# Pre-norm transformer block: splat attention followed by a gated feed-forward network

A Trainium2 kernel in raw Bass, and a series of changes to it. Each change is traced through the code, then its result is given.

The kernel walks 64 units (batch, stage, chunk) of 16 key tiles each, so 1024 ticks. Scalar exponentiates the scores held in the ring `ps_scores`, tensor accumulates them against the values in `ps_pv`, and vector copies each finished unit into one of two `o_raw` slots, inverts the denominators and multiplies. Sync stores every unit but the last into `attn_kept`; the last goes from `o_raw` straight into `attn`. Projections and feed-forward steps are side work that lay_side_work places on ticks, and the layer norms are set around them, with `ps_step` as the bank for preparation steps. Each engine walks the tick tables in order, and counted semaphores order the engines and the DMAs.

## The inputs

The reference program's inputs, by name, type and shape:

~~~text
L0_attn_x: float32 [4, 2048, 256]
L0_attn_splat_centers: float32 [16, 16, 16]
L0_attn_splat_deltas: float32 [16, 16, 16]
L0_attn_splat_log_scales: float32 [16, 16]
L0_attn_splat_log_amplitudes: float32 [16, 16]
L0_attn_movement_scale: float32 []
L0_attn_temperature: float32 []
L0_attn_qkv_w: float32 [768, 256]
L0_attn_out_w: float32 [256, 256]
L0_ffn_W_r: float32 [256, 256]
L0_ffn_W_k: float32 [256, 256]
L0_ffn_W_v: float32 [256, 256]
L0_ffn_mu_r: float32 [256]
L0_ffn_mu_k: float32 [256]
~~~

## The kernel

This version passes the check below. Parts that the changes do not touch are left out, as marked.

~~~python
from contextlib import ExitStack
import concourse.bass as bass
from concourse import mybir
ALU = mybir.AluOpType
ACT = mybir.ActivationFunctionType
AX = mybir.AxisListType
F32 = mybir.dt.float32
F32R = mybir.dt.float32r
I32 = mybir.dt.int32
P = 128
S = 16
HEADS = 4
CHUNK = 512
NB = 4
NC = 4
KT = 16
TT = 4
HALVES = 2
STAGES = 4
UNITS = NB * STAGES * NC
TICKS = UNITS * KT
RING = 3
PROB_SLOTS = 3
SAFE_BOUND = 60.0
LN_EPS = 1e-5
RSQRT_SEED = 0x5F3759DF
NEWTON = 3
LN_STEPS = 4 + 4 + 3 + 4 * NEWTON + 4
TERMS = 3
SHIFT_ROW = TERMS * S
ROWS = SHIFT_ROW + 1
PREP_STEPS = ("turn0", "turn1", "k0", "q0", "value0", "dist_k0", "dist_q0", "k1", "q1", "value1", "dist_k1", "dist_q1")
LATE_STEPS = ("turn0", "turn1", "k1", "q1", "dist_k1", "dist_q1")
FFN_STEPS = ("out0", "out1", "turn0", "turn1", "r0", "r1", "k0", "k1", "v0", "v1")
FFN_GAP = {"turn0": 6, "r0": 4, "v0": 4}
LATE_GAP = {"dist_k1": 2}
PIECES_PER_TICK = 0.61
SIDE_TICKS = TICKS + 40
EVENT_TICKS = SIDE_TICKS + 16
def unit_order():
    order = []
    for b in range(NB):
        for s in range(STAGES):
            if b == NB - 1 and s >= 2:
                continue
            order += [(b, s, i) for i in range(NC)]
    for i in range(NC):
        order += [(NB - 1, 2, i), (NB - 1, 3, i)]
    return order
UNIT = unit_order()
UNIT_OF = {which: u for u, which in enumerate(UNIT)}
FIRST_UNIT = {(b, s): min(UNIT_OF[b, s, i] for i in range(NC)) for b in range(NB) for s in range(STAGES)}
FINAL_UNIT = {(b, s): max(UNIT_OF[b, s, i] for i in range(NC)) for b in range(NB) for s in range(STAGES)}
FINISH = ("ffn", NB - 1, NC - 1)
def steps_of(task):
    return {"late": LATE_STEPS, "prep": PREP_STEPS, "ffn": FFN_STEPS}[task[0]]
def lay_side_work():
# ... lines 58 to 63 left out
    def due(state):
        tasks, at = state[:2]
        if at == len(tasks):
            return EVENT_TICKS
        kind, b, i = tasks[at]
        if kind == "ffn":
            return KT * (max(UNIT_OF[b, s, i] for s in range(STAGES)) + 12)
        return KT * FIRST_UNIT[b, 2 if kind == "late" else 0] - 30 * (NC - i) - 60
    credit = 0.0
    for tick in range(2, SIDE_TICKS):
        credit = min(credit + (PIECES_PER_TICK if tick < TICKS - 3 * KT else 1.0), 2.0)
        if credit < 1.0:
            continue
        for kind in sorted(("ffn", "prep"), key=lambda kind: (-state[kind][3], due(state[kind]))):
            tasks, at, step, part, ready = state[kind]
            if at == len(tasks):
                continue
            task = tasks[at]
            steps = steps_of(task)
            name = steps[step]
# ... lines 84 to 109 left out
PIECE, SPAN, STEP_NO, PREPS, FFNS = lay_side_work()
PREP_NO = {task: n for n, task in enumerate(PREPS)}
FFN_NO = {task: n for n, task in enumerate(FFNS + [FINISH])}
SIDE_STEPS = len(STEP_NO)
def halves_of(task):
    return (1,) if task[0] == "late" else (0, 1)
def begin(task, name):
    return SPAN[task, name][0]
def end(task, name):
    return SPAN[task, name][1]
def beside(placed):
# ... lines 121 to 124 left out
    return found
def stage_tick(b, s):
    before = (b, s - 2) if s >= 2 else (b - 1, s + 2)
    tick = KT * (FINAL_UNIT[before] + 1) + 2 if before in FINAL_UNIT else 1
    if b or s >= 2:
        tick = max([tick] + [end(("prep" if b else "late", b, i), f"dist_q{s // 2}") + 9 for i in range(NC)])
    if b:
        tick = max(tick, end(("prep", b, NC - 1), "value1") + 3)
    assert tick < KT * FIRST_UNIT[b, s] - 8, (b, s, tick)
    return tick
def max_tick(b, s):
    tick = KT * (FIRST_UNIT[b, s] - 1) + 8
    while any(first < tick <= last for first, last in SPAN.values()):
        tick += 1
    return tick
LATER_STAGES = [(b, s) for b in range(NB) for s in range(STAGES) if (b, s) != (0, 0)]
STAGE_NO = {which: n for n, which in enumerate(sorted(FIRST_UNIT, key=FIRST_UNIT.get))}
STAGE_AT = beside((stage_tick(b, s), (b, s)) for b, s in sorted(LATER_STAGES, key=FIRST_UNIT.get))
MAX_AT = beside((max_tick(b, s), (b, s)) for b, s in LATER_STAGES)
QUERIES_AT = beside((max_tick(*UNIT[u][:2]) if u == FIRST_UNIT[UNIT[u][:2]] else KT * (u - 1) + 1, u) for u in range(1, UNITS))
LEAVE_AT = beside((KT * (u + 1) + 1, u) for u in range(UNITS - 1))
EVICT_AT = beside((last, which) for which, (first, last) in SPAN.items())
X_AT = beside((max(begin(task, "turn0") - 18, 0), task) for task in PREPS)
PREP_LN_AT = beside((max(begin(task, "turn0") - (8, 6, 5, 3)[part], 0), (task, part)) for task in PREPS for part in range(4))
DIST_AT = beside((end(task, f"dist_q{half}"), (task, half)) for task in PREPS for half in halves_of(task))
V_AT = beside((end(task, "value1") + 2, task) for task in PREPS if task[0] == "prep")
FFN_AT = beside((begin(task, "out0") - 5, task) for task in FFNS)
FFN_LN_AT = beside((end(task, "out1") + 1 + part, (task, part)) for task in FFNS for part in range(4))
MIX_AT = beside((end(task, "turn1") + (1, 1, 2, 3)[part], (task, part)) for task in FFNS for part in range(4))
GATE_AT = beside((end(task, "r1") + 2, task) for task in FFNS)
OPEN_AT = beside((end(task, "r1") + (4, 4, 5, 6, 7)[part], (task, part)) for task in FFNS for part in range(5))
DONE_AT = beside((end(task, "v1") + 1, task) for task in FFNS)
class Count:
    def __init__(self, before):
        self.before, self.steps = before, 0
    def step(self):
        self.steps += 1
        return 1
    def total(self):
        return self.before + self.steps
def preln_block(nc, x, qkv_wT, out_wT, r_wT, k_wT, v_wT, cen_hds, del_hds, cen_hsd, del_hsd,
                log_scales, log_amps, movement, temperature, mu_r, mu_k, ident_in, headmask_in, out):
    D = x.shape[2]
    T = x.shape[1]
    assert x.shape == (NB, NC * CHUNK, HALVES * P)
    with ExitStack() as ctx:
        def sb(name, shape, dt=F32):
            return ctx.enter_context(nc.sbuf_tensor(name, shape, dt))
        def sem(name):
            return ctx.enter_context(nc.semaphore(name))
# ... lines 175 to 194 left out
        flag = sb("flag", [1, 1], I32)
        k_aug = sb("k_aug", [P, 2, 2, T], F32R)
        q_aug = sb("q_aug", [P, 2, 2, CHUNK], F32R)
        vals = sb("vals", [P, 2, KT, HEADS, 32])
        probs = sb("probs", [P, PROB_SLOTS, HEADS, CHUNK])
        o_raw = sb("o_raw", [P, 2, CHUNK])
        den_all = sb("den_all", [P, CHUNK])
        x_prep = sb("x_prep", [P, TT, D])
        h_prep = sb("h_prep", [P, TT, D])
        h_t = sb("h_t", [P, HALVES, CHUNK])
        qk = sb("qk", [P, 2, CHUNK])
        qk_sq = sb("qk_sq", [P, 2, CHUNK])
        weight = sb("weight", [P, 2, CHUNK])
# ... lines 208 to 227 left out
        ps_scores = ctx.enter_context(nc.psum_tensor("ps_scores", [P, RING, 2, CHUNK], F32))
        ps_pv = ctx.enter_context(nc.psum_tensor("ps_pv", [P, CHUNK], F32))
        ps_step = ctx.enter_context(nc.psum_tensor("ps_step", [P, CHUNK], F32))
        ps_setup = ps_scores[:, RING - 1, 1, :]
        q_parts = nc.dram_tensor("q_parts", [NB, D, TERMS, T], F32, kind="Internal").ap()
        k_parts = nc.dram_tensor("k_parts", [NB, D, TERMS, T], F32, kind="Internal").ap()
        v_kept = nc.dram_tensor("v_kept", [NB, T, D], F32, kind="Internal").ap()
        attn_kept = nc.dram_tensor("attn_kept", [NB, D, T], F32, kind="Internal").ap()
        shift_rows = nc.dram_tensor("shift_rows", [NB, HALVES * P // S, T], F32, kind="Internal").ap()
        consts_loaded = sem("consts_loaded")
        setup_act = sem("setup_act")
        setup_dve = sem("setup_dve")
        setup_pe = sem("setup_pe")
        ones_set = sem("ones_set")
        first_turned = sem("first_turned")
        first_copied = sem("first_copied")
# ... lines 244 to 258 left out
        k_loaded = [sem("k_loaded_even"), sem("k_loaded_odd")]
        v_loaded = [sem("v_loaded_even"), sem("v_loaded_odd")]
        scores_ready = sem("scores_ready")
        probs_ready = sem("probs_ready")
        pv_done = sem("pv_done")
        pv_free = sem("pv_free")
        den_inverted = sem("den_inverted")
        den_spread = sem("den_spread")
        scaled = sem("scaled")
        attn_stored = [sem("attn_stored_even"), sem("attn_stored_odd")]
        attn_loaded = sem("attn_loaded")
        x_ffn_loaded = [sem("x_ffn_loaded_even"), sem("x_ffn_loaded_odd")]
        ffn_ln = sem("ffn_ln")
        mix_steps = sem("mix_steps")
        k_squared = sem("k_squared")
        gate_exp = sem("gate_exp")
        gate_steps = sem("gate_steps")
# ... lines 276 to 280 left out
        MIX = 9
        GATE = 6
        MAX_TILES = KT * (HEADS * NC + 1)
        MAX_FREED = KT * (HEADS * (NC + 1) + 1)
        LOADS_Q = 16 * 4
        LOADS_K = 16 * 2
        LOADS_V = 16 * KT
        PARTS = 16 * 4
        ATTN = 16 * 4
        def q_count(u):
            return LOADS_Q * (u // 2 + 1)
        def stage_count(b, s):
            return 2 * b + s // 2 + 1
        def k_count(b, s):
            return LOADS_K * (stage_count(b, s) + (NC - 1 if s % 2 == 0 else 0))
        def v_count(b, s):
            return LOADS_V * stage_count(b, s)
# ... lines 298 to 306 left out
        def stored_count(task, half):
            return PARTS * (split_count(task, half, 0) // 4)
        def dist_pair_no(task, half):
            return split_count(task, half, 0) // 4
        def square_no(task, name):
            return 2 * (dist_pair_no(task, int(name[-1])) - NC) + (name[-2] == "q")
# ... lines 313 to 317 left out
        def step_no(task, name):
            if task == FINISH:
                return SIDE_STEPS + FFN_STEPS.index(name)
            return STEP_NO[task, name]
        def ln_before(task):
            return LN_STEPS * (NC + PREP_NO[task])
        def x_rows_of(what, b, i):
            return what[b, i * CHUNK:(i + 1) * CHUNK, :].rearrange("(n p) d -> p n d", p=P)
        block = ctx.enter_context(nc.Block())
        @block.sync
        def _(sp):
# ... lines 329 to 347 left out
            def parts_count(b, s, i):
                return stored_count(("prep" if b else "late", b, i), s // 2) + PARTS
            def attn_units(b, i):
                return max(UNIT_OF[b, s, i] for s in range(STAGES))
            def store_parts(b, i, half, split_total):
                rows = slice(half * P, (half + 1) * P)
                at = slice(i * CHUNK, (i + 1) * CHUNK)
                sp.wait_ge(split_steps, split_total - 2)
                sp.dma_start(out=k_parts[b, rows, 0:2, at], in_=parts[:, 0, 0:1, :].bitcast(F32).broadcast_to([P, 2, CHUNK])).then_inc(parts_stored, 16)
                sp.dma_start(out=k_parts[b, rows, 2:3, at], in_=parts[:, 0, 1:2, :].bitcast(F32)).then_inc(parts_stored, 16)
                sp.wait_ge(split_steps, split_total)
                sp.dma_start(out=q_parts[b, rows, 0:2, at], in_=parts[:, 1, :, :].bitcast(F32)).then_inc(parts_stored, 16)
                sp.dma_start(out=q_parts[b, rows, 2:3, at], in_=parts[:, 1, 0:1, :].bitcast(F32)).then_inc(parts_stored, 16)
            def aug_rows(dram, b, s, at, e):
                half, odd = s // 2, s % 2
                rows = dram[b, half * P:(half + 1) * P, :, at]
                return rows.rearrange("(a e s) j t -> e (s j) a t", a=2, s=S)[2 * e + odd]
            def load_k(b, s, at):
                for e in range(2):
                    sp.dma_start(out=k_aug[64 * e:64 * e + SHIFT_ROW, s % 2, :, at].bitcast(F32), in_=aug_rows(k_parts, b, s, at, e)
                                 ).then_inc(k_loaded[s % 2], 16)
            def load_q(u):
                b, s, i = UNIT[u]
                at = slice(i * CHUNK, (i + 1) * CHUNK)
                for e in range(2):
                    sp.dma_start(out=q_aug[64 * e:64 * e + SHIFT_ROW, u % 2, :, :].bitcast(F32), in_=aug_rows(q_parts, b, s, at, e)
                                 ).then_inc(q_loaded[u % 2], 16)
                    heads = shift_rows[b, 8 * (s // 2):8 * (s // 2) + 8, at].rearrange("(a e) t -> e a t", a=2)[2 * e + s % 2]
                    sp.dma_start(out=q_aug[64 * e + SHIFT_ROW:64 * e + ROWS, u % 2, :, :].bitcast(F32), in_=heads.unsqueeze(0)
                                 ).then_inc(q_loaded[u % 2], 16)
            def load_v(b, s):
                half, odd = s // 2, s % 2
                for kt in range(KT):
                    rows = v_kept[b, kt * P:(kt + 1) * P, half * P:(half + 1) * P]
                    rows = rows.rearrange("p (c e d) -> p c e d", e=2, d=S)[:, :, odd, :]
                    sp.dma_start(out=vals[:, odd, kt, :, S * odd:S * odd + S], in_=rows).then_inc(v_loaded[odd], 16)
            def max_pass(b, s, u):
                sp.wait_ge(k_loaded[s % 2], k_count(b, s))
                stage = STAGE_NO[b, s]
                half, odd = s // 2, s % 2
                for qt in range(KT):
                    if u >= 2:
                        sp.wait_ge(scores_ready, 2 * KT * (u - 1))
                    sp.wait_ge(max_mm, MAX_TILES * stage + (HEADS * NC + 1) * qt + 1)
                    for e in range(2):
                        sp.dma_start(out=q_aug[64 * e:64 * e + SHIFT_ROW, u % 2, :, 0:P].bitcast(F32),
                                     in_=aug_rows(q_parts, b, s, slice(qt * P, (qt + 1) * P), e)).then_inc(max_q_loaded, 16)
                    sp.wait_ge(max_free, MAX_FREED * stage + (HEADS * (NC + 1) + 1) * (qt + 1) + 1)
                    heads = shift_rows[b, 8 * half:8 * half + 8, qt * P:(qt + 1) * P].rearrange("(c e) t -> e c t", e=2)[odd]
                    sp.dma_start(out=heads, in_=max_rows[:, :].bitcast(F32)).then_inc(max_stored, 16)
                    sp.wait_ge(max_stored, 16 * (KT * stage + qt + 1))
            sp.dma_start(out=x_prep[:, :, :], in_=x_rows_of(x, 0, 0)).then_inc(x_loaded, 16)
            for to, of in consts:
                sp.dma_start(out=to, in_=of).then_inc(consts_loaded, 16)
            sp.wait_ge(setup_dve, SETUP_SHIFT)
            for b in range(NB):
                for half in range(HALVES):
                    heads = shift_rows[b, 8 * half:8 * half + 8, :].rearrange("h (i t) -> h i t", t=CHUNK)
                    sp.dma_start(out=heads, in_=parts[0:P:S, half, 0:1, :].bitcast(F32).broadcast_to([P // S, NC, CHUNK])).then_inc(shifts_stored, 16)
            sp.wait_ge(setup_dve, SETUP_STEPS)
            unsafe = sp.value_load(flag[0:1, 0:1], min_val=0, max_val=1)
            for i in range(NC):
# ... lines 410 to 415 left out
                sp.wait_ge(parts_stored, PARTS * (i + 1))
                sp.wait_ge(ones_set, 4)
                load_k(0, 0, slice(i * CHUNK, (i + 1) * CHUNK))
            sp.wait_ge(shifts_stored, 16 * NB * HALVES)
            with sp.If(unsafe == 1):
                max_pass(0, 0, 0)
            load_q(0)
            sp.wait_ge(v_stored, 16 * NC)
            load_v(0, 0)
            def store_attn(u):
                b, s, i = UNIT[u]
                half, odd = s // 2, s % 2
                sp.wait_ge(scaled, u + 1)
                for c in range(HEADS):
                    row = half * P + 32 * c + S * odd
                    sp.dma_start(out=attn_kept[b, row:row + S, i * CHUNK:(i + 1) * CHUNK],
                                 in_=o_raw[32 * c + S * odd:32 * c + S * odd + S, u % 2, :]).then_inc(attn_stored[u % 2], 16)
            for tick in range(EVENT_TICKS):
                for task in X_AT.get(tick, ()):
                    sp.wait_ge(prep_ln, ln_before(task))
                    sp.dma_start(out=x_prep[:, :, :], in_=x_rows_of(x, *task[1:])).then_inc(x_loaded, 16)
                for u in LEAVE_AT.get(tick - 6, ()):
                    store_attn(u)
                for task, half in DIST_AT.get(tick - 6, ()):
                    store_parts(task[1], task[2], half, split_count(task, half, 0) + 4)
                for task in V_AT.get(tick, ()):
                    sp.wait_ge(step_free, STEP_NO[task, "value1"] + 1)
                    sp.dma_start(out=x_rows_of(v_kept, *task[1:]), in_=v_rows[:, :, :]).then_inc(v_stored, 16)
                for b, s in STAGE_AT.get(tick, ()):
# ... lines 445 to 464 left out
                for task in FFN_AT.get(tick, ()):
                    n = FFN_NO[task]
                    b, i = task[1:]
                    if n >= 2:
                        sp.wait_ge(gate_steps, GATE * (n - 1))
                    sp.dma_start(out=x_ffn[:, n % 2, :, :], in_=x_rows_of(x, b, i)).then_inc(x_ffn_loaded[n % 2], 16)
                    for odd in range(2):
                        sp.wait_ge(attn_stored[odd], ATTN * ((attn_units(b, i) - odd) // 2 + 1))
                    if n:
                        sp.wait_ge(step_mm, STEP_NO[FFNS[n - 1], "out1"] + 1)
                    sp.dma_start(out=attn[:, :, :], in_=attn_kept[b, :, i * CHUNK:(i + 1) * CHUNK].rearrange("(a p) t -> p a t", p=P)
                                 ).then_inc(attn_loaded, 16)
                for task in DONE_AT.get(tick - 1, ()):
                    sp.wait_ge(gate_steps, GATE * (FFN_NO[task] + 1))
                    sp.dma_start(out=x_rows_of(out, *task[1:]), in_=gate_in[:, :, :]).then_inc(out_stored, 16)
            n = FFN_NO[FINISH]
            b, i = FINISH[1:]
            sp.wait_ge(gate_steps, GATE * (n - 1))
            sp.dma_start(out=x_ffn[:, n % 2, :, :], in_=x_rows_of(x, b, i)).then_inc(x_ffn_loaded[n % 2], 16)
            sp.wait_ge(attn_stored[0], ATTN * (UNITS // 2))
            sp.wait_ge(attn_stored[1], ATTN * (UNITS // 2 - 1))
            sp.wait_ge(step_mm, SIDE_STEPS)
            at = slice(i * CHUNK, (i + 1) * CHUNK)
            sp.dma_start(out=attn[:, 0, :], in_=attn_kept[b, 0:P, at]).then_inc(attn_loaded, 16)
            for c in range(HEADS):
                sp.dma_start(out=attn[32 * c:32 * c + S, 1, :], in_=attn_kept[b, P + 32 * c:P + 32 * c + S, at]).then_inc(attn_loaded, 16)
            sp.wait_ge(scaled, UNITS)
            for c in range(HEADS):
                rows = slice(32 * c + S, 32 * c + 2 * S)
                sp.dma_start(out=attn[rows, 1, :], in_=o_raw[rows, (UNITS - 1) % 2, :]).then_inc(attn_loaded, 16)
            sp.wait_ge(gate_steps, GATE * (n + 1))
            sp.dma_start(out=x_rows_of(out, b, i), in_=gate_in[:, :, :]).then_inc(out_stored, 16)
            sp.wait_ge(out_stored, 16 * (n + 1))
        @block.tensor
        def _(pe):
# ... lines 500 to 511 left out
            def values(tick):
                u, kt = tick // KT, tick % KT
                b, s, _ = UNIT[u]
                if kt == 0:
                    if u:
                        pe.wait_ge(pv_free, u)
                    if u == FIRST_UNIT[b, s]:
                        pe.wait_ge(v_loaded[s % 2], v_count(b, s))
# ... lines 520 to 534 left out
            def columns_out(w, cols, rhs, half, bank):
                return pe.matmul(bank, w[:, half, cols:cols + P], rhs, start=(half == 0), stop=(half == HALVES - 1))
            def prep_piece(task, name, part):
# ... lines 538 to 547 left out
                elif name.startswith("dist"):
                    which = name[5] == "q"
                    if part == 0:
                        pe.wait_ge(squared, square_no(task, name) + 1)
                        mm = pe.matmul(bank, headmask[:, :], qk_sq[:, 0 + which, :], start=True, stop=False)
                    else:
# ... lines 554 to 559 left out
            def ffn_piece(task, name, part):
                bank = ffn_bank(task, name)
                n = FFN_NO[task]
                if part == 0:
                    ahead = 2 * RING - 1 if task == FINISH else 0
                    pe.wait_ge(step_free, max(step_no(task, name) - ahead, SIDE_STEPS if task == FINISH else 0))
                index = int(name[-1])
                if name == "out0" and part == 0:
                    pe.wait_ge(attn_loaded, 16 * (n + 1) + (16 * 2 * HEADS if task == FINISH else 0))
                if name == "turn0":
                    pe.wait_ge(ffn_ln, LN_STEPS * (n + 1))
                if name == "r0" and part == 0:
                    pe.wait_ge(mix_steps, MIX * n + 5)
                if name == "k0" and part == 0:
                    pe.wait_ge(mix_steps, MIX * (n + 1))
                if name == "v0" and part == 0:
                    pe.wait_ge(k_squared, 2 * (n + 1))
                if name.startswith("turn"):
                    mm = turn(h_ffn, index, bank)
# ... lines 579 to 588 left out
            def max_pass(b, s, u):
                stage = STAGE_NO[b, s]
                done = [STEP_NO[which] + 1 for which, (first, _) in SPAN.items() if u and first < max_tick(b, s)]
                if done:
                    pe.wait_ge(step_free, max(done))
                with pe.Fori(0, KT) as qt:
                    pe.wait_ge(max_free, MAX_FREED * stage + (HEADS * (NC + 1) + 1) * qt + 1)
                    pe.wait_ge(max_q_loaded, 32 * (KT * stage + qt + 1))
                    for c in range(HEADS):
                        rows = slice(64 * (c % 2), 64 * (c % 2) + SHIFT_ROW)
                        for kc in range(NC):
                            pe.wait_ge(max_free, MAX_FREED * stage + (HEADS * (NC + 1) + 1) * qt + (NC + 1) * c + kc + 1)
                            pe.matmul(ps_step[:, :], q_aug[rows, u % 2, c // 2, 0:P],
                                      k_aug[rows, s % 2, c // 2, kc * CHUNK:(kc + 1) * CHUNK], start=True, stop=True
                                      ).then_inc(max_mm, 1)
                    pe.wait_ge(max_free, MAX_FREED * stage + (HEADS * (NC + 1) + 1) * qt + (NC + 1) * HEADS + 1)
                    pe.transpose(ps_step[0:HEADS, 0:P], row_max[:, :], ident[:, :]).then_inc(max_mm, 1)
                pe.wait_ge(max_free, MAX_FREED * (stage + 1) + 1)
            def first_turns(i):
                pe.wait_ge(prep_ln, LN_STEPS * (i + 1))
# ... lines 609 to 612 left out
            def first_bank(n):
                return ps_scores[:, n // 2, n % 2, :]
# ... lines 615 to 652 left out
            pe.wait_ge(first_evicted, 6 * NC)
            pe.wait_ge(ones_set, 4)
            with pe.If(unsafe == 1):
                max_pass(0, 0, 0)
# ... lines 657 to 678 left out
        def _(act):
            def exponentials(g):
                act.wait_ge(scores_ready, g + 1)
                tick, pair = g // 2, g % 2
                act.activation(probs[:, tick % PROB_SLOTS, 2 * pair:2 * pair + 2, :], ps_scores[:, g % RING, :, :],
                               ACT.Exp).then_inc(probs_ready, 1)
            def gate_exponentials(task):
                n = FFN_NO[task]
                act.wait_ge(step_free, step_no(task, "r1") + 1)
                act.activation(gate[:, :, :], gate_in[:, :, :], ACT.Exp, scale=-1.0).then_inc(gate_exp, 1)
            def first_copies(i):
                turned = (h_t, mixed_r)[i % 2]
                for half, bank in ((0, ps_step[:, :]), (1, ps_pv[:, :])):
                    act.wait_ge(first_turned, HALVES * i + half + 1)
                    if i >= 2:
                        act.wait_ge(first_mm, 4 * (i - 1))
                    act.activation(turned[:, half, :], bank, ACT.Copy).then_inc(first_copied, 1)
            def first_evictions(i):
                for nth in range(2):
                    bank = ps_scores[:, 0, nth, :]
                    act.wait_ge(first_mm, 4 * i + nth + 1)
                    if i:
                        act.wait_ge(first_dist, 2 * (i - 1) + nth + 1)
                    act.activation(qk[:, nth, :], bank, ACT.Copy).then_inc(first_evicted, 1)
                    act.activation(qk_sq[:, nth, :], bank, ACT.Square).then_inc(first_evicted, 1)
                for pair in range(2):
                    act.wait_ge(first_mm, 4 * i + 2 + pair + 1)
                    if i:
                        act.wait_ge(v_stored, 16 * i)
                    act.activation(v_rows[:, 2 * pair:2 * pair + 2, :], ps_scores[:, 1, pair, :].rearrange("p (n d) -> p n d", d=D),
                                   ACT.Copy).then_inc(first_evicted, 1)
            act.wait_ge(consts_loaded, 16 * N_CONSTS)
            act.activation(params[:, 0:1], params[:, 0:1], ACT.Exp, scale=-1.0).then_inc(setup_act, 1)
            act.activation(inv_var[:, :], inv_var[:, :], ACT.Exp).then_inc(setup_act, 1)
            act.activation(amp[:, :], amp[:, :], ACT.Exp).then_inc(setup_act, 1)
            first_copies(0)
            act.wait_ge(setup_dve, SETUP_STEPS)
            for i in range(NC):
                first_evictions(i)
                if i + 1 < NC:
                    first_copies(i + 1)
                act.wait_ge(first_summed, 2 * (i + 1))
                act.activation(weight[:, :, :], weight[:, :, :], ACT.Exp, scale=inv_var[:, 0:1]).then_inc(weighted, 1)
            for tick in range(EVENT_TICKS):
                if tick < TICKS:
                    exponentials(2 * tick)
                for task, half in DIST_AT.get(tick - 2, ()):
                    act.wait_ge(step_free, STEP_NO[task, f"dist_q{half}"] + 1)
                    act.activation(weight[:, :, :], weight[:, :, :], ACT.Exp, scale=inv_var[:, half:half + 1]).then_inc(weighted, 1)
                for task in GATE_AT.get(tick, ()):
                    gate_exponentials(task)
                if tick < TICKS:
                    exponentials(2 * tick + 1)
            gate_exponentials(FINISH)
        @block.gpsimd
        def _(pool):
            for half in range(2):
                pool.memset(k_aug[32 + 64 * half:64 + 64 * half, :, :, :].bitcast(F32), 1.0).then_inc(ones_set, 1)
                pool.wait_ge(ones_set, 2 * half + 1)
                pool.memset(vals[:, half, :, :, :], 1.0).then_inc(ones_set, 1)
                pool.wait_ge(ones_set, 2 * half + 2)
            qk_squares = k_squares = 0
            for tick in range(SIDE_TICKS):
                for task, name in EVICT_AT.get(tick, ()):
                    if task[0] != "ffn" and name in ("k0", "q0", "k1", "q1"):
                        which = name[0] == "q"
                        pool.wait_ge(step_free, STEP_NO[task, name] + 1)
                        pool.tensor_tensor(qk_sq[:, 0 + which, :], qk[:, 0 + which, :], qk[:, 0 + which, :], ALU.mult).then_inc(squared, 1)
                        qk_squares += 1
                        pool.wait_ge(squared, qk_squares)
                    if task[0] == "ffn" and name in ("k0", "k1"):
                        half = int(name[1])
                        pool.wait_ge(step_free, STEP_NO[task, name] + 1)
                        pool.tensor_tensor(k_act[:, half, :], k_act[:, half, :], k_act[:, half, :], ALU.mult).then_inc(k_squared, 1)
                        k_squares += 1
                        pool.wait_ge(k_squared, k_squares)
            for half in range(HALVES):
                pool.wait_ge(step_free, step_no(FINISH, f"k{half}") + 1)
                pool.tensor_tensor(k_act[:, half, :], k_act[:, half, :], k_act[:, half, :], ALU.mult).then_inc(k_squared, 1)
                pool.wait_ge(k_squared, k_squares + half + 1)
        @block.vector
        def _(v):
            even_den = [S + i % S for i in range(32)]
            odd_den = [i % S for i in range(32)]
            def layernorm(kind, nth, xin, h, steps_sem, part):
                stats, moments, ln_v, ln_y, ln_a = ln_tiles[kind]
                base = LN_STEPS * nth
                if part == 0:
# ... lines 767 to 818 left out
            def sum_squares(dst, bank, half):
                return v.tensor_scalar(dst, bank, cen_sq[:, half:half + 1], 0.0, ALU.add, ALU.max)
            def evict_prep(task, name):
                v.wait_ge(step_mm, STEP_NO[task, name] + 1)
                bank = ps_step[:, :]
                index = int(name[-1])
                if name.startswith("turn"):
                    v.tensor_copy(h_t[:, index, :], bank).then_inc(step_free, 1)
                elif name.startswith("value"):
                    if index == 0:
                        v.wait_ge(v_stored, 16 * (PREP_NO[task]))
                    v.tensor_copy(v_rows[:, 2 * index:2 * index + 2, :], bank.rearrange("p (n d) -> p n d", d=D)).then_inc(step_free, 1)
                elif name.startswith("dist"):
                    if name[5] == "k":
                        v.wait_ge(split_steps, split_count(task, index, 0))
                    sum_squares(weight[:, 0 + (name[5] == "q"), :], bank, index).then_inc(step_free, 1)
                else:
                    v.tensor_copy(qk[:, 0 + (name[0] == "q"), :], bank).then_inc(step_free, 1)
            def evict_ffn(task, name):
                n = FFN_NO[task]
                if name == "out0":
                    v.wait_ge(x_ffn_loaded[n % 2], 16 * (n // 2 + 1))
                if name == "r0" and n:
                    v.wait_ge(out_stored, 16 * n)
                v.wait_ge(step_mm, step_no(task, name) + 1)
                bank = ffn_bank(task, name)
                index = int(name[-1])
                two = slice(2 * index, 2 * index + 2)
                wide = bank.rearrange("p (n d) -> p n d", d=D)
                if name.startswith("out"):
                    rows = x_ffn[:, n % 2, two, :]
                    v.tensor_tensor(rows, wide, rows, ALU.add).then_inc(step_free, 1)
                elif name.startswith("turn"):
                    if index == 0:
                        carry(task)
                    v.tensor_copy(h2_t[:, index, 1:1 + CHUNK], bank).then_inc(step_free, 1)
                elif name.startswith("r"):
                    v.tensor_scalar(gate_in[:, two, :], wide, -87.0, None, ALU.max).then_inc(step_free, 1)
                elif name.startswith("k"):
                    v.tensor_scalar(k_act[:, index, :], bank, 0.0, None, ALU.max).then_inc(step_free, 1)
                else:
                    v.wait_ge(gate_steps, GATE * n + 5)
                    v.tensor_tensor(gate_in[:, two, :], wide, gate[:, two, :], ALU.mult).then_inc(step_free, 1)
# ... lines 862 to 869 left out
            def mix(task, part):
                n = Count(MIX * FFN_NO[task] + 1 + 2 * part)
                which, half = divmod(part, 2)
                dst = (mixed_r, mixed_k)[which]
                v.wait_ge(step_free, step_no(task, "turn1") + 1)
                v.wait_ge(mix_steps, n.total())
                v.tensor_scalar(tmp[:, part % 2, :], h2_t[:, half, 0:CHUNK], one_minus_mu[:, which, half:half + 1], None,
                                ALU.mult).then_inc(mix_steps, n.step())
                v.wait_ge(mix_steps, n.total())
                v.scalar_tensor_tensor(out=dst[:, half, :], in0=h2_t[:, half, 1:1 + CHUNK], scalar=mu[:, which, half:half + 1],
                                       in1=tmp[:, part % 2, :], op0=ALU.mult, op1=ALU.add).then_inc(mix_steps, n.step())
            def open_gate(task, part):
# ... lines 882 to 885 left out
                else:
                    v.wait_ge(gate_steps, GATE * FFN_NO[task] + 1)
                    v.reciprocal(gate[:, part - 1, :], gate[:, part - 1, :]).then_inc(gate_steps, n.step())
            def finish(task):
                n = FFN_NO[task]
                v.wait_ge(step_free, step_no(task, "v1") + 1)
                v.tensor_tensor(gate_in[:, :, :], gate_in[:, :, :], x_ffn[:, n % 2, :, :], ALU.add).then_inc(gate_steps, 1)
            def take(u):
                v.wait_ge(pv_done, u + 1)
                if u >= 2:
                    v.wait_ge(attn_stored[u % 2], ATTN * (u // 2))
                v.tensor_copy(o_raw[:, u % 2, :], ps_pv[:, :]).then_inc(pv_free, 1)
            def max_pass(b, s, u):
                stage = STAGE_NO[b, s]
                each = HEADS * (NC + 1) + 1
                with v.Fori(0, KT) as qt:
                    for c in range(HEADS):
                        for kc in range(NC):
                            v.wait_ge(max_mm, MAX_TILES * stage + (HEADS * NC + 1) * qt + NC * c + kc + 2)
                            v.tensor_reduce(tile_max[:, kc:kc + 1], ps_step[:, :], AX.X, ALU.max).then_inc(max_free, 1)
                        v.wait_ge(max_free, MAX_FREED * stage + each * qt + (NC + 1) * c + NC + 1)
                        v.tensor_reduce(row_max[:, c:c + 1], tile_max[:, :], AX.X, ALU.max, negate=True).then_inc(max_free, 1)
                        v.wait_ge(max_free, MAX_FREED * stage + each * qt + (NC + 1) * (c + 1) + 1)
                    v.wait_ge(max_mm, MAX_TILES * stage + (HEADS * NC + 1) * (qt + 1) + 1)
                    v.tensor_copy(max_rows[:, :], ps_step[0:HEADS, 0:P]).then_inc(max_free, 1)
            n = Count(0)
            def after():
                v.wait_ge(setup_dve, n.total())
# ... lines 914 to 919 left out
            v.wait_ge(setup_act, 3)
            v.tensor_scalar(params[:, 1:2], params[:, 1:2], 0.1, 10.0, ALU.max, ALU.min).then_inc(setup_dve, n.step())
            after()
            v.reciprocal(params[:, 1:2], params[:, 1:2]).then_inc(setup_dve, n.step())
            v.tensor_scalar(amp[:, :], amp[:, :], 1e-6, 10.0, ALU.max, ALU.min).then_inc(setup_dve, n.step())
            after()
            v.tensor_scalar(amp[:, :], amp[:, :], params[:, 1:2], None, ALU.mult).then_inc(setup_dve, n.step())
# ... lines 927 to 937 left out
            after()
            v.reciprocal(params[:, 0:1], params[:, 0:1]).then_inc(setup_dve, n.step())
            after()
            v.tensor_scalar(params[:, 0:1], params[:, 0:1], 0.2, None, ALU.mult).then_inc(setup_dve, n.step())
# ... lines 942 to 950 left out
            for half in range(HALVES):
                v.tensor_tensor(cross[:, half, :].rearrange("p (h s) -> p h s", s=S),
                                headmask[:, :].rearrange("p (h s) -> p h s", s=S),
                                cen_t[:, half:half + 1, :].broadcast_to([P, P // S, S]),
                                ALU.mult).then_inc(setup_dve, n.step())
            v.tensor_scalar(inv_var[:, :], inv_var[:, :], 0.01, 2.0, ALU.max, ALU.min).then_inc(setup_dve, n.step())
            after()
            v.tensor_tensor(inv_var[:, :], inv_var[:, :], inv_var[:, :], ALU.mult).then_inc(setup_dve, n.step())
            after()
            v.tensor_scalar(inv_var[:, :], inv_var[:, :], 1e-8, None, ALU.add).then_inc(setup_dve, n.step())
            after()
            v.reciprocal(inv_var[:, :], inv_var[:, :]).then_inc(setup_dve, n.step())
            after()
            v.tensor_scalar(inv_var[:, :], inv_var[:, :], -0.5, None, ALU.mult).then_inc(setup_dve, n.step())
            v.tensor_scalar(one_minus_mu[:, :, :], mu[:, :, :], -1.0, 1.0, ALU.mult, ALU.add).then_inc(setup_dve, n.step())
            v.wait_ge(setup_pe, 2)
            v.tensor_reduce(flag_f[:, 0:1], ps_setup[0:1, 0:HALVES * P], AX.X, ALU.max).then_inc(setup_dve, n.step())
            after()
            v.tensor_scalar(flag[:, :], flag_f[:, 0:1], SAFE_BOUND, None, ALU.is_gt).then_inc(setup_dve, n.step())
# ... lines 970 to 987 left out
            for tick in range(EVENT_TICKS):
# ... lines 989 to 991 left out
                if tick < TICKS and tick % KT == KT - 1:
                    take(tick // KT)
                for task, name in EVICT_AT.get(tick, ()):
                    if task[0] == "ffn":
                        evict_ffn(task, name)
                    else:
                        evict_prep(task, name)
                for u in LEAVE_AT.get(tick, ()):
                    v.wait_ge(pv_free, u + 1)
                    if u:
                        v.wait_ge(scaled, u)
                    v.stream_shuffle(den_all[:, :], o_raw[:, u % 2, :], odd_den if UNIT[u][1] % 2 else even_den).then_inc(den_spread, 1)
                for u in LEAVE_AT.get(tick - 2, ()):
                    v.wait_ge(den_spread, u + 1)
                    v.reciprocal(den_all[:, :], den_all[:, :]).then_inc(den_inverted, 1)
                for u in LEAVE_AT.get(tick - 5, ()):
                    v.wait_ge(den_inverted, u + 1)
                    v.tensor_tensor(o_raw[:, u % 2, :], o_raw[:, u % 2, :], den_all[:, :], ALU.mult).then_inc(scaled, 1)
                for task, part in MIX_AT.get(tick, ()):
                    mix(task, part)
                for task, part in OPEN_AT.get(tick, ()):
                    open_gate(task, part)
                for task in DONE_AT.get(tick, ()):
                    finish(task)
                for task, part in PREP_LN_AT.get(tick, ()):
# ... lines 1017 to 1028 left out
            u = UNITS - 1
            v.wait_ge(pv_free, u + 1)
            v.wait_ge(scaled, u)
            v.stream_shuffle(den_all[:, :], o_raw[:, u % 2, :], odd_den if UNIT[u][1] % 2 else even_den).then_inc(den_inverted, 1)
            v.wait_ge(den_inverted, u + 1)
            v.reciprocal(den_all[:, :], den_all[:, :]).then_inc(den_inverted, 1)
            v.wait_ge(den_inverted, u + 2)
            v.tensor_tensor(o_raw[:, u % 2, :], o_raw[:, u % 2, :], den_all[:, :], ALU.mult).then_inc(scaled, 1)
            n = FFN_NO[FINISH]
            evict_ffn(FINISH, "out0")
            evict_ffn(FINISH, "out1")
            v.wait_ge(step_free, step_no(FINISH, "out1") + 1)
            for part in range(4):
                layernorm("ffn", n, x_ffn[:, n % 2, :, :], h_ffn, ffn_ln, part)
# ... lines 1043 to 1053 left out
N_CONSTS = 17
SETUP_AMP = 4
SETUP_BOUND = 5
SETUP_SHIFT = 7
SETUP_STEPS = 25
def kernel(L0_attn_x, L0_attn_splat_centers, L0_attn_splat_deltas, L0_attn_splat_log_scales,
# ... lines 1060 to 1064 left out
    def laid(a, shape=None):
        a = np.asarray(a)
        return np.ascontiguousarray(a if shape is None else a.reshape(shape))
    heads, splats, hd = np.shape(L0_attn_splat_centers)
    x = laid(L0_attn_x)
    def dims_first(a):
        return laid(np.transpose(np.asarray(a), (0, 2, 1)), (heads * hd, splats))
    def columns(a):
        return laid(laid(a, (-1, P)).T)
# ... lines 1074 to 1095 left out
    args = [nc.dram_tensor(name, a.shape, mybir.dt.from_np(a.dtype), kind="ExternalInput").ap()
            for name, a in arrays.items()]
    out = nc.dram_tensor("out", x.shape, F32, kind="ExternalOutput").ap()
# ... lines 1099 to 1102 left out
~~~

## The check

Each version is built for the chip and then run in the instruction-level simulator with its race detector on. The run must end, and the outputs must be finite and agree with the reference within bounds. A version can fail by a data race (a PSUM bank conflict among them), a semaphore race, a deadlock, NaN or inf, wrong values, a read of memory that it has not written, or a refusal by the build. The simulator fills memory that was never written with NaN and refuses most reads of bytes that still belong to an earlier tile.

## Change 1, to the kernel above

This one passes the check and is taken as given; a later change starts from it.

~~~diff
--- before.py
+++ after.py
@@ -34,7 +34,7 @@
 FFN_STEPS = ("out0", "out1", "turn0", "turn1", "r0", "r1", "k0", "k1", "v0", "v1")
 FFN_GAP = {"turn0": 6, "r0": 4, "v0": 4}
 LATE_GAP = {"dist_k1": 2}
-PIECES_PER_TICK = 0.61
+PIECES_PER_TICK = 0.6
 SIDE_TICKS = TICKS + 40
 EVENT_TICKS = SIDE_TICKS + 16
 def unit_order():
@@ -68,7 +68,7 @@
         kind, b, i = tasks[at]
         if kind == "ffn":
             return KT * (max(UNIT_OF[b, s, i] for s in range(STAGES)) + 12)
-        return KT * FIRST_UNIT[b, 2 if kind == "late" else 0] - 30 * (NC - i) - 60
+        return KT * FIRST_UNIT[b, 2 if kind == "late" else 0] - 30 * (NC - i) - 45
     credit = 0.0
     for tick in range(2, SIDE_TICKS):
         credit = min(credit + (PIECES_PER_TICK if tick < TICKS - 3 * KT else 1.0), 2.0)
~~~

## Change 2, to the kernel above

~~~diff
--- before.py
+++ after.py
@@ -265,7 +265,7 @@
         den_inverted = sem("den_inverted")
         den_spread = sem("den_spread")
         scaled = sem("scaled")
-        attn_stored = [sem("attn_stored_even"), sem("attn_stored_odd")]
+        attn_stored = sem("attn_stored")
         attn_loaded = sem("attn_loaded")
         x_ffn_loaded = [sem("x_ffn_loaded_even"), sem("x_ffn_loaded_odd")]
         ffn_ln = sem("ffn_ln")
@@ -429,7 +429,7 @@
                 for c in range(HEADS):
                     row = half * P + 32 * c + S * odd
                     sp.dma_start(out=attn_kept[b, row:row + S, i * CHUNK:(i + 1) * CHUNK],
-                                 in_=o_raw[32 * c + S * odd:32 * c + S * odd + S, u % 2, :]).then_inc(attn_stored[u % 2], 16)
+                                 in_=o_raw[32 * c + S * odd:32 * c + S * odd + S, u % 2, :]).then_inc(attn_stored, 16)
             for tick in range(EVENT_TICKS):
                 for task in X_AT.get(tick, ()):
                     sp.wait_ge(prep_ln, ln_before(task))
@@ -468,8 +468,7 @@
                     if n >= 2:
                         sp.wait_ge(gate_steps, GATE * (n - 1))
                     sp.dma_start(out=x_ffn[:, n % 2, :, :], in_=x_rows_of(x, b, i)).then_inc(x_ffn_loaded[n % 2], 16)
-                    for odd in range(2):
-                        sp.wait_ge(attn_stored[odd], ATTN * ((attn_units(b, i) - odd) // 2 + 1))
+                    sp.wait_ge(attn_stored, ATTN * (attn_units(b, i) + 1))
                     if n:
                         sp.wait_ge(step_mm, STEP_NO[FFNS[n - 1], "out1"] + 1)
                     sp.dma_start(out=attn[:, :, :], in_=attn_kept[b, :, i * CHUNK:(i + 1) * CHUNK].rearrange("(a p) t -> p a t", p=P)
@@ -481,8 +480,7 @@
             b, i = FINISH[1:]
             sp.wait_ge(gate_steps, GATE * (n - 1))
             sp.dma_start(out=x_ffn[:, n % 2, :, :], in_=x_rows_of(x, b, i)).then_inc(x_ffn_loaded[n % 2], 16)
-            sp.wait_ge(attn_stored[0], ATTN * (UNITS // 2))
-            sp.wait_ge(attn_stored[1], ATTN * (UNITS // 2 - 1))
+            sp.wait_ge(attn_stored, ATTN * (UNITS - 1))
             sp.wait_ge(step_mm, SIDE_STEPS)
             at = slice(i * CHUNK, (i + 1) * CHUNK)
             sp.dma_start(out=attn[:, 0, :], in_=attn_kept[b, 0:P, at]).then_inc(attn_loaded, 16)
@@ -893,7 +891,7 @@
             def take(u):
                 v.wait_ge(pv_done, u + 1)
                 if u >= 2:
-                    v.wait_ge(attn_stored[u % 2], ATTN * (u // 2))
+                    v.wait_ge(attn_stored, ATTN * (u - 1))
                 v.tensor_copy(o_raw[:, u % 2, :], ps_pv[:, :]).then_inc(pv_free, 1)
             def max_pass(b, s, u):
                 stage = STAGE_NO[b, s]
~~~

The change replaces the even and odd attn_stored semaphores with one attn_stored that every store_attn DMA increments, and rewrites the waits as running totals. Two things are to be checked: whether the totals before the attn loads cover every store those loads read, and whether ATTN * (u - 1) in take(u) can be reached only once unit u - 2's stores have finished reading o_raw[:, u % 2, :].

For ("ffn", 3, 2), `unit_order` puts the last stage at unit 61, so `sp.wait_ge(attn_stored, ATTN * (attn_units(b, i) + 1))` asks for 64 * 62 = 3968, the sum of units 0 to 61. store_attn(62) adds 64 more and waits only for `scaled` 63. That follows take(62), whose own wait, 64 * 61 = 3904, covers units 0 to 60. Unit 61's and unit 62's stores can therefore be in flight together.

The Trainium skill's DMA page says that the 16 increments of a DMA come from engines that finish independently, so a later DMA's early ones can fill an earlier one's count. From 3904, any 64 increments out of the eight DMAs reach 3968. A load queued behind both groups can read rows that unit 61 has not written.

take(63) asks for the same 3968. Vector's multiply for unit 62, at tick 1014, stands before take(63) at tick 1023, so unit 62's stores can be out there too. The count does not prove that unit 61's stores have finished reading `o_raw` slot 1.

Verdict: it fails with a semaphore race.

Result: the version failed with a semaphore race.

~~~text
SemaphoreRace: SP (I-3350) waits for semaphore $134 attn_stored >= 3968, which can be met by SP (I-3338) (incremented it to 3920), SP (I-3339) (incremented it to 3936), SP (I-3340) (incremented it to 3952), SP (I-3341) (incremented it to 3968) and also by SP (I-3343) (incremented it to 3984), SP (I-3344) (incremented it to 4000), SP (I-3345) (incremented it to 4016), SP (I-3346) (incremented it to 4032): on hardware the wait may pass after either.
~~~

## Change 3, to the kernel above

~~~diff
--- before.py
+++ after.py
@@ -234,6 +234,7 @@
         v_kept = nc.dram_tensor("v_kept", [NB, T, D], F32, kind="Internal").ap()
         attn_kept = nc.dram_tensor("attn_kept", [NB, D, T], F32, kind="Internal").ap()
         shift_rows = nc.dram_tensor("shift_rows", [NB, HALVES * P // S, T], F32, kind="Internal").ap()
+        den_kept = nc.dram_tensor("den_kept", [2, HEADS, CHUNK], F32, kind="Internal").ap()
         consts_loaded = sem("consts_loaded")
         setup_act = sem("setup_act")
         setup_dve = sem("setup_dve")
@@ -565,7 +566,7 @@
                     pe.wait_ge(step_free, max(step_no(task, name) - ahead, SIDE_STEPS if task == FINISH else 0))
                 index = int(name[-1])
                 if name == "out0" and part == 0:
-                    pe.wait_ge(attn_loaded, 16 * (n + 1) + (16 * 2 * HEADS if task == FINISH else 0))
+                    pe.wait_ge(attn_loaded, 16 * (n + 1) + (16 * HEADS if task == FINISH else 0))
                 if name == "turn0":
                     pe.wait_ge(ffn_ln, LN_STEPS * (n + 1))
                 if name == "r0" and part == 0:
~~~

The change declares an internal DRAM tensor den_kept that nothing uses yet, and lowers the attn_loaded count that out0 of FINISH waits for by 16 * HEADS. Two things are to be checked: whether the new count is reached only after every DMA that fills attn for FINISH has landed, and whether declaring den_kept leaves the build and the other DRAM tensors unaffected.

FINISH is the last of NB * NC = 16 feed-forward tasks, so its n is 15, and the earlier loads have added 15 * 16 = 240 to `attn_loaded`. For FINISH sync issues one DMA into `attn[:, 0, :]`, four into `attn[32 * c:32 * c + S, 1, :]` and, after `sp.wait_ge(scaled, UNITS)`, four from `o_raw` into `attn[rows, 1, :]`. Nine DMAs add 144, for a final 384.

The new wait is 16 * 16 + 16 * 4 = 320, which is 80 above 240: five DMAs out of nine. The first five can reach it before an `o_raw` copy has been issued. Since all nine share one semaphore and finish independently, copies from the second group can also stand in for unfinished ones of the first. Either way out0 can start while rows of `attn` are still to be written, and the count does not say which.

`den_kept` takes 2 * 4 * 512 floats, 16 KiB of DRAM under its own name. No instruction touches it and the other tensors keep their shapes, so the second place holds; the wait breaks.

Verdict: it fails with a semaphore race.

Result: the version failed with a semaphore race.

~~~text
SemaphoreRace: PE (I-15785) waits for semaphore $136 attn_loaded >= 320, which can be met by SP (I-3376) (incremented it to 256), SP (I-3377) (incremented it to 272), SP (I-3378) (incremented it to 288), SP (I-3379) (incremented it to 304), SP (I-3380) (incremented it to 320) and also by SP (I-3379) (incremented it to 304), SP (I-3380) (incremented it to 320), SP (I-3382) (incremented it to 336), SP (I-3383) (incremented it to 352), SP (I-3384) (incremented it to 368): on hardware the wait may pass after either.
~~~

## Change 4, on top of change 1

~~~diff
--- before.py
+++ after.py
@@ -198,6 +198,7 @@
         vals = sb("vals", [P, 2, KT, HEADS, 32])
         probs = sb("probs", [P, PROB_SLOTS, HEADS, CHUNK])
         o_raw = sb("o_raw", [P, 2, CHUNK])
+        den_few = sb("den_few", [P, CHUNK * HEADS // P])
         den_all = sb("den_all", [P, CHUNK])
         x_prep = sb("x_prep", [P, TT, D])
         h_prep = sb("h_prep", [P, TT, D])
@@ -234,6 +235,7 @@
         v_kept = nc.dram_tensor("v_kept", [NB, T, D], F32, kind="Internal").ap()
         attn_kept = nc.dram_tensor("attn_kept", [NB, D, T], F32, kind="Internal").ap()
         shift_rows = nc.dram_tensor("shift_rows", [NB, HALVES * P // S, T], F32, kind="Internal").ap()
+        den_kept = nc.dram_tensor("den_kept", [2, HEADS, CHUNK], F32, kind="Internal").ap()
         consts_loaded = sem("consts_loaded")
         setup_act = sem("setup_act")
         setup_dve = sem("setup_dve")
@@ -262,10 +264,12 @@
         probs_ready = sem("probs_ready")
         pv_done = sem("pv_done")
         pv_free = sem("pv_free")
+        den_sent = sem("den_sent")
         den_inverted = sem("den_inverted")
+        den_kept_done = sem("den_kept_done")
         den_spread = sem("den_spread")
         scaled = sem("scaled")
-        attn_stored = [sem("attn_stored_even"), sem("attn_stored_odd")]
+        attn_stored = sem("attn_stored")
         attn_loaded = sem("attn_loaded")
         x_ffn_loaded = [sem("x_ffn_loaded_even"), sem("x_ffn_loaded_odd")]
         ffn_ln = sem("ffn_ln")
@@ -422,6 +426,24 @@
             load_q(0)
             sp.wait_ge(v_stored, 16 * NC)
             load_v(0, 0)
+            def send_den(u):
+                odd = UNIT[u][1] % 2
+                sp.wait_ge(pv_free, u + 1)
+                if u:
+                    sp.wait_ge(den_inverted, u)
+                    sp.wait_ge(den_kept_done, 16 * u)
+                sp.dma_start(out=den_few[:, :], in_=o_raw[S * (1 - odd):P:32, u % 2, :]).then_inc(den_sent, 16)
+            def spread_den(u):
+                sp.wait_ge(den_inverted, u + 1)
+                if u >= 2:
+                    sp.wait_ge(den_spread, 16 * (u - 1))
+                flat = den_kept[u % 2].rearrange("c (k t) -> (c k) t", t=CHUNK * HEADS // P)
+                sp.dma_start(out=flat, in_=den_few[:, :]).then_inc(den_kept_done, 16)
+                sp.wait_ge(den_kept_done, 16 * (u + 1))
+                if u:
+                    sp.wait_ge(scaled, u)
+                sp.dma_start(out=den_all[:, :], in_=den_kept[u % 2].unsqueeze(1).broadcast_to([HEADS, 32, CHUNK])
+                             ).then_inc(den_spread, 16)
             def store_attn(u):
                 b, s, i = UNIT[u]
                 half, odd = s // 2, s % 2
@@ -429,11 +451,15 @@
                 for c in range(HEADS):
                     row = half * P + 32 * c + S * odd
                     sp.dma_start(out=attn_kept[b, row:row + S, i * CHUNK:(i + 1) * CHUNK],
-                                 in_=o_raw[32 * c + S * odd:32 * c + S * odd + S, u % 2, :]).then_inc(attn_stored[u % 2], 16)
+                                 in_=o_raw[32 * c + S * odd:32 * c + S * odd + S, u % 2, :]).then_inc(attn_stored, 16)
             for tick in range(EVENT_TICKS):
                 for task in X_AT.get(tick, ()):
                     sp.wait_ge(prep_ln, ln_before(task))
                     sp.dma_start(out=x_prep[:, :, :], in_=x_rows_of(x, *task[1:])).then_inc(x_loaded, 16)
+                for u in LEAVE_AT.get(tick, ()):
+                    send_den(u)
+                for u in LEAVE_AT.get(tick - 3, ()):
+                    spread_den(u)
                 for u in LEAVE_AT.get(tick - 6, ()):
                     store_attn(u)
                 for task, half in DIST_AT.get(tick - 6, ()):
@@ -468,8 +494,7 @@
                     if n >= 2:
                         sp.wait_ge(gate_steps, GATE * (n - 1))
                     sp.dma_start(out=x_ffn[:, n % 2, :, :], in_=x_rows_of(x, b, i)).then_inc(x_ffn_loaded[n % 2], 16)
-                    for odd in range(2):
-                        sp.wait_ge(attn_stored[odd], ATTN * ((attn_units(b, i) - odd) // 2 + 1))
+                    sp.wait_ge(attn_stored, ATTN * (attn_units(b, i) + 1))
                     if n:
                         sp.wait_ge(step_mm, STEP_NO[FFNS[n - 1], "out1"] + 1)
                     sp.dma_start(out=attn[:, :, :], in_=attn_kept[b, :, i * CHUNK:(i + 1) * CHUNK].rearrange("(a p) t -> p a t", p=P)
@@ -481,8 +506,7 @@
             b, i = FINISH[1:]
             sp.wait_ge(gate_steps, GATE * (n - 1))
             sp.dma_start(out=x_ffn[:, n % 2, :, :], in_=x_rows_of(x, b, i)).then_inc(x_ffn_loaded[n % 2], 16)
-            sp.wait_ge(attn_stored[0], ATTN * (UNITS // 2))
-            sp.wait_ge(attn_stored[1], ATTN * (UNITS // 2 - 1))
+            sp.wait_ge(attn_stored, ATTN * (UNITS - 1))
             sp.wait_ge(step_mm, SIDE_STEPS)
             at = slice(i * CHUNK, (i + 1) * CHUNK)
             sp.dma_start(out=attn[:, 0, :], in_=attn_kept[b, 0:P, at]).then_inc(attn_loaded, 16)
@@ -893,7 +917,7 @@
             def take(u):
                 v.wait_ge(pv_done, u + 1)
                 if u >= 2:
-                    v.wait_ge(attn_stored[u % 2], ATTN * (u // 2))
+                    v.wait_ge(attn_stored, ATTN * (u - 1))
                 v.tensor_copy(o_raw[:, u % 2, :], ps_pv[:, :]).then_inc(pv_free, 1)
             def max_pass(b, s, u):
                 stage = STAGE_NO[b, s]
@@ -996,16 +1020,11 @@
                         evict_ffn(task, name)
                     else:
                         evict_prep(task, name)
-                for u in LEAVE_AT.get(tick, ()):
-                    v.wait_ge(pv_free, u + 1)
-                    if u:
-                        v.wait_ge(scaled, u)
-                    v.stream_shuffle(den_all[:, :], o_raw[:, u % 2, :], odd_den if UNIT[u][1] % 2 else even_den).then_inc(den_spread, 1)
                 for u in LEAVE_AT.get(tick - 2, ()):
-                    v.wait_ge(den_spread, u + 1)
-                    v.reciprocal(den_all[:, :], den_all[:, :]).then_inc(den_inverted, 1)
+                    v.wait_ge(den_sent, 16 * (u + 1))
+                    v.reciprocal(den_few[:, :], den_few[:, :]).then_inc(den_inverted, 1)
                 for u in LEAVE_AT.get(tick - 5, ()):
-                    v.wait_ge(den_inverted, u + 1)
+                    v.wait_ge(den_spread, 16 * (u + 1))
                     v.tensor_tensor(o_raw[:, u % 2, :], o_raw[:, u % 2, :], den_all[:, :], ALU.mult).then_inc(scaled, 1)
                 for task, part in MIX_AT.get(tick, ()):
                     mix(task, part)
~~~

The change sends each denominator except the last unit's through den_few and den_kept by DMA, inverts it in den_few, spreads it into den_all, and merges attn_stored into one semaphore. Two things are to be checked: whether den_few, den_kept and den_all are each rewritten only after their previous readers finish, and whether take(u)'s attn_stored wait implies that unit u - 2's stores have finished reading o_raw.

With L as unit u's LEAVE_AT tick, send_den runs at L, the inversion at L + 2, spread_den at L + 3, the multiply at L + 5 and store_attn at L + 6. send_den(u) rewrites `den_few` after `den_inverted` u and `den_kept_done` 16 * u, so unit u - 1's inversion and its DMA read are over. spread_den(u) rewrites `den_kept[u % 2]` after `den_spread` 16 * (u - 1). Unit u - 1's broadcast was issued after `scaled` u - 1, itself behind that same count, so it cannot fill it. `den_all` is rewritten after `scaled` u, its last reader.

store_attn(u - 1) precedes spread_den(u) on sync. The `den_kept` write has 128 rows on both sides, so it uses 16 engines. The Trainium skill's DMA page says that each engine's increment lands only after that engine's earlier writes. `sp.wait_ge(den_kept_done, 16 * (u + 1))` thus proves unit u - 1's 64 increments landed before store_attn(u) issues. No two units' stores overlap, and 64 * (u - 1) in take(u) means units 0 to u - 2 have left `o_raw`.

Verdict: it passes the check.

Result: the version passed the check.

## Change 5, on top of change 4

~~~diff
--- before.py
+++ after.py
@@ -34,7 +34,7 @@
 FFN_STEPS = ("out0", "out1", "turn0", "turn1", "r0", "r1", "k0", "k1", "v0", "v1")
 FFN_GAP = {"turn0": 6, "r0": 4, "v0": 4}
 LATE_GAP = {"dist_k1": 2}
-PIECES_PER_TICK = 0.6
+PIECES_PER_TICK = 0.61
 SIDE_TICKS = TICKS + 40
 EVENT_TICKS = SIDE_TICKS + 16
 def unit_order():
@@ -68,13 +68,13 @@
         kind, b, i = tasks[at]
         if kind == "ffn":
             return KT * (max(UNIT_OF[b, s, i] for s in range(STAGES)) + 12)
-        return KT * FIRST_UNIT[b, 2 if kind == "late" else 0] - 30 * (NC - i) - 45
+        return KT * FIRST_UNIT[b, 2 if kind == "late" else 0] - 30 * (NC - i) - 60
     credit = 0.0
     for tick in range(2, SIDE_TICKS):
         credit = min(credit + (PIECES_PER_TICK if tick < TICKS - 3 * KT else 1.0), 2.0)
         if credit < 1.0:
             continue
-        for kind in sorted(("ffn", "prep"), key=lambda kind: (-state[kind][3], due(state[kind]))):
+        for kind in sorted(("ffn", "prep"), key=lambda kind: due(state[kind])):
             tasks, at, step, part, ready = state[kind]
             if at == len(tasks):
                 continue
@@ -128,8 +128,6 @@
     tick = KT * (FINAL_UNIT[before] + 1) + 2 if before in FINAL_UNIT else 1
     if b or s >= 2:
         tick = max([tick] + [end(("prep" if b else "late", b, i), f"dist_q{s // 2}") + 9 for i in range(NC)])
-    if b:
-        tick = max(tick, end(("prep", b, NC - 1), "value1") + 3)
     assert tick < KT * FIRST_UNIT[b, s] - 8, (b, s, tick)
     return tick
 def max_tick(b, s):
@@ -389,17 +387,17 @@
                 sp.wait_ge(k_loaded[s % 2], k_count(b, s))
                 stage = STAGE_NO[b, s]
                 half, odd = s // 2, s % 2
-                for qt in range(KT):
+                with sp.Fori(0, KT) as qt:
                     if u >= 2:
                         sp.wait_ge(scores_ready, 2 * KT * (u - 1))
                     sp.wait_ge(max_mm, MAX_TILES * stage + (HEADS * NC + 1) * qt + 1)
                     for e in range(2):
                         sp.dma_start(out=q_aug[64 * e:64 * e + SHIFT_ROW, u % 2, :, 0:P].bitcast(F32),
-                                     in_=aug_rows(q_parts, b, s, slice(qt * P, (qt + 1) * P), e)).then_inc(max_q_loaded, 16)
+                                     in_=aug_rows(q_parts, b, s, bass.ds(qt * P, P), e)).then_inc(max_q_loaded, 16)
                     sp.wait_ge(max_free, MAX_FREED * stage + (HEADS * (NC + 1) + 1) * (qt + 1) + 1)
-                    heads = shift_rows[b, 8 * half:8 * half + 8, qt * P:(qt + 1) * P].rearrange("(c e) t -> e c t", e=2)[odd]
+                    heads = shift_rows[b, 8 * half:8 * half + 8, bass.ds(qt * P, P)].rearrange("(c e) t -> e c t", e=2)[odd]
                     sp.dma_start(out=heads, in_=max_rows[:, :].bitcast(F32)).then_inc(max_stored, 16)
-                    sp.wait_ge(max_stored, 16 * (KT * stage + qt + 1))
+                    sp.wait_ge(max_stored, 16 * (KT * stage + 1) + 16 * qt)
             sp.dma_start(out=x_prep[:, :, :], in_=x_rows_of(x, 0, 0)).then_inc(x_loaded, 16)
             for to, of in consts:
                 sp.dma_start(out=to, in_=of).then_inc(consts_loaded, 16)
@@ -508,10 +506,9 @@
             sp.dma_start(out=x_ffn[:, n % 2, :, :], in_=x_rows_of(x, b, i)).then_inc(x_ffn_loaded[n % 2], 16)
             sp.wait_ge(attn_stored, ATTN * (UNITS - 1))
             sp.wait_ge(step_mm, SIDE_STEPS)
-            at = slice(i * CHUNK, (i + 1) * CHUNK)
-            sp.dma_start(out=attn[:, 0, :], in_=attn_kept[b, 0:P, at]).then_inc(attn_loaded, 16)
-            for c in range(HEADS):
-                sp.dma_start(out=attn[32 * c:32 * c + S, 1, :], in_=attn_kept[b, P + 32 * c:P + 32 * c + S, at]).then_inc(attn_loaded, 16)
+            at = attn_kept[b, :, i * CHUNK:(i + 1) * CHUNK].rearrange("(a p) t -> p a t", p=P)
+            sp.dma_start(out=attn[:, :, :], in_=at).then_inc(attn_loaded, 16)
+            sp.wait_ge(attn_loaded, 16 * (n + 1))
             sp.wait_ge(scaled, UNITS)
             for c in range(HEADS):
                 rows = slice(32 * c + S, 32 * c + 2 * S)
@@ -589,7 +586,7 @@
                     pe.wait_ge(step_free, max(step_no(task, name) - ahead, SIDE_STEPS if task == FINISH else 0))
                 index = int(name[-1])
                 if name == "out0" and part == 0:
-                    pe.wait_ge(attn_loaded, 16 * (n + 1) + (16 * 2 * HEADS if task == FINISH else 0))
+                    pe.wait_ge(attn_loaded, 16 * (n + 1) + (16 * HEADS if task == FINISH else 0))
                 if name == "turn0":
                     pe.wait_ge(ffn_ln, LN_STEPS * (n + 1))
                 if name == "r0" and part == 0:
@@ -758,28 +755,21 @@
         def _(pool):
             for half in range(2):
                 pool.memset(k_aug[32 + 64 * half:64 + 64 * half, :, :, :].bitcast(F32), 1.0).then_inc(ones_set, 1)
-                pool.wait_ge(ones_set, 2 * half + 1)
                 pool.memset(vals[:, half, :, :, :], 1.0).then_inc(ones_set, 1)
-                pool.wait_ge(ones_set, 2 * half + 2)
-            qk_squares = k_squares = 0
             for tick in range(SIDE_TICKS):
-                for task, name in EVICT_AT.get(tick, ()):
-                    if task[0] != "ffn" and name in ("k0", "q0", "k1", "q1"):
+                if tick in PIECE:
+                    task, name, part = PIECE[tick]
+                    if part == 1 and task[0] != "ffn" and name in ("k0", "q0", "k1", "q1"):
                         which = name[0] == "q"
                         pool.wait_ge(step_free, STEP_NO[task, name] + 1)
                         pool.tensor_tensor(qk_sq[:, 0 + which, :], qk[:, 0 + which, :], qk[:, 0 + which, :], ALU.mult).then_inc(squared, 1)
-                        qk_squares += 1
-                        pool.wait_ge(squared, qk_squares)
-                    if task[0] == "ffn" and name in ("k0", "k1"):
+                    if part == 1 and task[0] == "ffn" and name in ("k0", "k1"):
                         half = int(name[1])
                         pool.wait_ge(step_free, STEP_NO[task, name] + 1)
                         pool.tensor_tensor(k_act[:, half, :], k_act[:, half, :], k_act[:, half, :], ALU.mult).then_inc(k_squared, 1)
-                        k_squares += 1
-                        pool.wait_ge(k_squared, k_squares)
             for half in range(HALVES):
                 pool.wait_ge(step_free, step_no(FINISH, f"k{half}") + 1)
                 pool.tensor_tensor(k_act[:, half, :], k_act[:, half, :], k_act[:, half, :], ALU.mult).then_inc(k_squared, 1)
-                pool.wait_ge(k_squared, k_squares + half + 1)
         @block.vector
         def _(v):
             even_den = [S + i % S for i in range(32)]
~~~

The change restores the schedule constants, sorts side work by due time alone, drops stage_tick's value1 bound, loops sync's max_pass, merges FINISH's attn load and thins gpsimd's waits. Two things are to be checked: whether a step begun in ps_step still finishes and is evicted before another step's pieces enter that bank, and whether each STAGE_AT tick still follows the v_rows stores its stage needs.

The sort key is now `due(state[kind])` alone; the part count that ranked a begun step first is gone. stage_tick now bounds a first-half stage by dist_q0, while value1 comes later in PREP_STEPS. FINISH's merged load also reads rows of `attn_kept` that unit 63 never stores. The instructions that these three affect stand in or after the tick loop, and sync reaches that loop only behind `sp.wait_ge(ones_set, 4)`, so the memsets that give those four counts come first.

With half 0, the `k_aug` memset covers partitions 32 to 63. Core k serves partitions 16k to 16k + 15 of an instruction, counted here from the instruction's first partition, so core 0 writes 32 to 47 and core 1 writes 48 to 63. The `vals` memset covers 128 partitions, and there core 2 writes 32 to 47.

The Trainium skill's GPSIMD page says that a core starts the next Pool instruction once its own share is done. Core 2 has no share in the first memset. With `pool.wait_ge(ones_set, 2 * half + 1)` removed, cores 0 and 2 can write partitions 32 to 47 together. The bytes differ, but two cores writing the same sixteen partitions at once can corrupt data.

Verdict: it fails with a data race.

Result: the version failed with a data race.

~~~text
RaceCondition: Serialization hazard (Pool instruction with Q7 core 0 writing SBUF partitions 32-47 then Pool instruction with Q7 core 2 writing SBUF partitions 32-47): the earlier instruction is Pool instruction #5 and engine Pool is only synchronized with Pool instructions through #4 when the current instruction issues; two Q7 cores both reading, or both writing, the same 16 SBUF partitions at the same time can corrupt data and hang the Pool engine (seen on trn2 hardware). Make the Pool engine wait for the earlier instruction's completion before it issues the current one.
Earlier instruction:
I-19602 :  PL Memset out=[dt.float32@k_aug_set+262144:[[8192, 32], [1, 8192]]] mode=Const constant=1065353216  update:S[ones_set]++1
Current instruction:
[cut]
~~~
